# A change to a kernel

A Trainium2 kernel in raw Bass. Each change is traced through the code before it is run; then its result is given, and at the end why.

## The inputs

From the reference program:

~~~python
kernel_name = 'mk_seq_postln_d1_jaxref_r4_91b065'
~~~

The reference program's inputs, by name, type and shape:

~~~text
L0_attn_hidden_states: float32 [8, 1024, 256]
L0_attn_Wq: float32 [256, 256]
L0_attn_bq: float32 [256]
L0_attn_Wk: float32 [256, 256]
L0_attn_bk: float32 [256]
L0_attn_Wv: float32 [256, 256]
L0_attn_bv: float32 [256]
L0_attn_Wo: float32 [256, 256]
L0_attn_bo: float32 [256]
L0_ffn_ln1_g: float32 [256]
L0_ffn_ln1_b: float32 [256]
L0_ffn_w1: float32 [1024, 256]
L0_ffn_b1: float32 [1024]
L0_ffn_ln2_g: float32 [1024]
L0_ffn_ln2_b: float32 [1024]
L0_ffn_w2: float32 [256, 1024]
L0_ffn_b2: float32 [256]
~~~

## The kernel

This version passes the check below. Parts that the changes do not touch are left out, as marked.

~~~python
from contextlib import ExitStack
import concourse.bass as bass
from concourse import mybir
F32 = mybir.dt.float32
F32R = mybir.dt.float32r
ALU = mybir.AluOpType
ACT = mybir.ActivationFunctionType
AX = mybir.AxisListType
P = 128
ATTN_EPS = 1e-6
LN_EPS = 1e-5
SCALE_FLOOR = 1e-5
class Uses:
    def __init__(self, first, bank, banks):
        self.first, self.bank, self.banks, self.k = first, bank, banks, 0
    def take(self):
        k = self.k
        self.k += 1
        return self.first + k, (self.bank + k) % self.banks
class Half:
    def __init__(self, n, lap=0):
        self.n, self.lap, self.par = n, lap, n % 2
    def at(self, per_half, k=0):
        return per_half * self.n + k + 2 * per_half * self.lap
    def ahead(self, d):
        return Half(self.n + d, self.lap)
def block_kernel(nc, x, Wq, bq, Wk, bk, Wv, bv, Wo, bo, ln1_g, ln1_b, w1, b1, ln2_g, ln2_b, w2, b2, out):
    B, S, E = x.shape
    HID = w1.shape[0]
    HEADS = 16
    HD = E // HEADS
    TOK = 512
    NH = B * S // TOK
    NT = TOK // P
    EC = E // P
    HC = HID // P
    HB = P // HD
    AW = P + HB
    VW = P + 4
    assert S == 2 * TOK and EC == 2 and HC == 8 and NT == 4 and NH % 2 == 0 and NH >= 6
    T_PRO, M_PRO, F_PRO = 23, 2 * NT, 2 * EC
    T_AT, M_AT, F_AT = [T_PRO], [M_PRO], [F_PRO]
    for n in range(NH + 1):
        near, late = n < NH - 2, n >= 1
# ... lines 45 to 47 left out
    T_PER, M_PER, F_PER = T_AT[3] - T_AT[2], M_AT[3] - M_AT[2], F_AT[3] - F_AT[2]
    assert (2 * T_PER) % 3 == 0 and M_PER % 2 == 0 and F_PER % 2 == 0
    def t_uses(h):
        return Uses(T_AT[h.n] + 2 * T_PER * h.lap, T_AT[h.n] % 3, 3)
    def m_uses(h):
        return Uses(M_AT[h.n] + 2 * M_PER * h.lap, M_AT[h.n] % 2, 2)
    def f_uses(h):
        return Uses(F_AT[h.n] + 2 * F_PER * h.lap, F_AT[h.n] % 2, 2)
    def after(eng, sem, count):
        if not isinstance(count, int) or count > 0:
            eng.wait_ge(sem, count)
    x_v = x.rearrange("b s e -> (b s) e").rearrange("(n p t) e -> p n t e", p=P, t=NT)
    out_v = out.rearrange("b s e -> (b s) e").rearrange("(n p t) e -> p n t e", p=P, t=NT)
    with ExitStack() as ctx:
        def sb(name, shape, dt=F32):
            return ctx.enter_context(nc.sbuf_tensor(name, shape, dt))
        def sem(name):
            return ctx.enter_context(nc.semaphore(name))
        T = [ctx.enter_context(nc.psum_tensor(f"T{i}", [P, 512], F32)) for i in range(3)]
        M = [ctx.enter_context(nc.psum_tensor(f"M{i}", [P, 512], F32)) for i in range(2)]
        F = [ctx.enter_context(nc.psum_tensor(f"F{i}", [P, 512], F32)) for i in range(2)]
        state = ctx.enter_context(nc.psum_tensor("state", [P, 512], F32))
# ... lines 70 to 82 left out
        VEC = {"bq": (0, EC), "g1": (EC, EC), "c1": (2 * EC, EC), "b1": (3 * EC, HC),
               "g2": (3 * EC + HC, HC), "c2": (3 * EC + 2 * HC, HC)}
        NV = 3 * EC + 3 * HC
# ... lines 86 to 88 left out
        minus_bq = sb("minus_bq", [P, EC])
# ... lines 90 to 107 left out
        xt_hi = sb("xt_hi", [P, EC, TOK], F32R)
        xt_lo = sb("xt_lo", [P, EC, TOK], F32R)
# ... lines 110 to 124 left out
        exp_q = z[:].rearrange("p t e -> p (t e)").rearrange("p (c s) -> p c s", c=EC)
        ht_hi, ht_lo = at_hi, at_lo
# ... lines 127 to 130 left out
        y2 = sb("y2", [P, 2, NT, E])
# ... lines 132 to 141 left out
        st3 = sb("st3", [P, NT, 6])
        mv3 = sb("mv3", [P, NT, 2])
        var3 = sb("var3", [P, NT])
        r3 = sb("r3", [P, NT])
# ... lines 146 to 148 left out
        shift3 = sb("shift3", [P, NT])
# ... lines 150 to 165 left out
        f_filled = sem("f_filled")
        x_hi_made = sem("x_hi_made")
        relu_q_made = sem("relu_q_made")
        relu_k_made = sem("relu_k_made")
        exp_q_made = sem("exp_q_made")
        q_made = sem("q_made")
# ... lines 172 to 182 left out
        z_made = sem("z_made")
        h_hi_made = sem("h_hi_made")
        gelu_made = sem("gelu_made")
        g_hi_made = sem("g_hi_made")
        g_odd_made = sem("g_odd_made")
        g_lo_made = sem("g_lo_made")
        ln2_step = sem("ln2_step")
        r2_made = sem("r2_made")
        y2_step = sem("y2_step")
        r3_made = sem("r3_made")
        out_made = sem("out_made")
        out_free = [sem("out_free_0"), sem("out_free_1")]
        def vcol(name, k):
            return vec[:, VEC[name][0] + k:VEC[name][0] + k + 1]
        def f32(ap):
            return ap.bitcast(F32)
        block = ctx.enter_context(nc.Block())
        @block.sync
        def _(sp):
            def load_x(h):
                sp.dma_start(x_in[:, h.par], x_v[:, h.at(1)]).then_inc(x_loaded[h.par], 16)
            load_x(Half(0))
            for i, w in enumerate([Wq, Wk, Wv]):
                dst = w_raw[i][:, 0:EC, :]
                sp.dma_start(dst, w.rearrange("(c p) e -> p c e", p=P)).then_inc(w_loaded[i], 16)
            for name, v in (("bq", bq), ("g1", ln1_g), ("c1", ln1_b), ("b1", b1), ("g2", ln2_g), ("c2", ln2_b)):
                at, n = VEC[name]
                sp.dma_start(vec_rows[at:at + n, :], v.rearrange("(c p) -> c p", p=P)).then_inc(vec_loaded, 16)
            sp.dma_start(bk_row[:], bk.rearrange("(a e) -> a e", a=1)).then_inc(rows_loaded, 16)
            for dst, v in ((bv_all, bv), (bo_all, bo), (b2_all, b2)):
                sp.dma_start(dst[:], v.rearrange("(a e) -> a e", a=1).to_broadcast([P, E])).then_inc(rows_loaded, 16)
            sp.dma_start(w1_raw.rearrange("p a (b e) -> p (a b) e", e=E),
                         w1.rearrange("(j p) e -> p j e", p=P)).then_inc(ffn_loaded[0], 16)
            sp.dma_start(w2_raw.rearrange("p (c a) e -> p c (a e)", c=EC),
                         w2.rearrange("(c p) h -> p c h", p=P)).then_inc(ffn_loaded[1], 16)
            sp.dma_start(w_raw[3][:, 0:EC, :], Wo.rearrange("(c p) e -> p c e", p=P)).then_inc(w_loaded[3], 16)
            load_x(Half(1))
            for n in (0, 1):
                sp.wait_ge(t_filled, X_TURNED[n])
                sp.wait_ge(x_bo_made, n + 1)
                load_x(Half(n + 2))
            def half(h):
                if h.n + 4 < NH:
                    sp.wait_ge(t_filled, T_AT[h.n] + 2 * T_PER * h.lap)
                    sp.wait_ge(x_bo_made, h.at(1, 3))
                    load_x(h.ahead(4))
                if h.n >= 2:
                    store(h.ahead(-2))
            def store(h):
                sp.wait_ge(out_made, h.at(NT, NT))
                sp.dma_start(out_v[:, h.at(1)], y2[:, h.par]).then_inc(out_free[h.par], 16)
            half(Half(0))
            half(Half(1))
            with sp.Fori(0, LAPS) as lap:
                half(Half(2, lap))
                half(Half(3, lap))
            for n in TAIL:
                half(Half(n))
            store(Half(NH - 2))
            store(Half(NH - 1))
            for par in (0, 1):
                sp.wait_ge(out_free[par], 16 * (NH // 2 + 1))
        @block.gpsimd
        def _(pool):
# ... lines 247 to 262 left out
            def rows_plus_bo(h):
                pool.wait_ge(x_loaded[h.par], 16 * (h.n // 2 + 1) + 16 * h.lap)
                pool.tensor_tensor(x_bo[:, h.par], x_in[:, h.par], bo_all[:, None, :].to_broadcast([P, NT, E]),
                                   ALU.add).then_inc(x_bo_made, 1)
            pool.wait_ge(rows_loaded, 64)
            rows_plus_bo(Half(0))
            rows_plus_bo(Half(1))
            def power2(h):
                pool.wait_ge(ln2_step, h.at(NT + 2, NT + 2))
                pool.tensor_tensor(r2[:], var2[:], minus_half[:, 0:NT], ALU.pow).then_inc(r2_made, 1)
                pool.wait_ge(r2_made, h.at(2, 1))
                pool.tensor_tensor(r2_step[:], r2[:], step[:, 1:2].to_broadcast([P, NT]), ALU.mult).then_inc(r2_made, 1)
            def power3(h):
                pool.wait_ge(y2_step, h.at(3 * NT + 1, 3 * NT + 1))
                after(pool, out_made, h.at(NT))
                pool.tensor_tensor(r3[:], var3[:], minus_half[:, 0:NT], ALU.pow).then_inc(r3_made, 1)
                pool.wait_ge(r3_made, h.at(3, 1))
                pool.tensor_tensor(mean_r3[:], mv3[:, :, 0], r3[:], ALU.mult).then_inc(r3_made, 1)
                pool.wait_ge(r3_made, h.at(3, 2))
                pool.tensor_tensor(shift3[:], mean_r3[:], minus_ones[:], ALU.mult).then_inc(r3_made, 1)
            def half(h):
                pool.wait_ge(ln1_step, h.at(2 * NT + 2, 2 * NT + 2))
                pool.tensor_tensor(r1[:, 1], var1[:, 1], minus_half[:, 0:NT], ALU.pow).then_inc(r1_made, 1)
                pool.tensor_tensor(r1[:, 0], var1[:, 0], minus_half[:, 0:NT], ALU.pow).then_inc(r1_made, 1)
                pool.wait_ge(r1_made, h.at(4, 2))
                pool.tensor_tensor(mean_r1[:], mv1[:, :, 0], r1[:, 0], ALU.mult).then_inc(r1_made, 1)
                pool.wait_ge(r1_made, h.at(4, 3))
                pool.tensor_tensor(shift1[:], mean_r1[:], minus_ones[:], ALU.mult).then_inc(r1_made, 1)
                pool.wait_ge(r1_made, h.at(4, 4))
                if h.n >= 1:
                    power2(h.ahead(-1))
                if h.n < NH - 2:
                    rows_plus_bo(h.ahead(2))
                for t in range(NT):
                    pool.tensor_scalar(x1_e[:, h.par, t], y1[:, t], r1[:, 0, t:t + 1], shift1[:, t:t + 1],
                                       ALU.mult, ALU.add).then_inc(x1_made, 1)
                pool.wait_ge(x1_made, h.at(NT, NT))
                pool.tensor_tensor(x1_e[:, h.par], x1_e[:, h.par], e_all[:, None, :].to_broadcast([P, NT, E]),
                                   ALU.add).then_inc(x1_e_made, 1)
                if h.n >= 1:
                    power3(h.ahead(-1))
            pool.wait_ge(prep, PREP_END)
            half(Half(0))
            half(Half(1))
            with pool.Fori(0, LAPS) as lap:
                half(Half(2, lap))
                half(Half(3, lap))
            for n in TAIL:
                half(Half(n))
            power2(Half(NH - 1))
            power3(Half(NH - 1))
        @block.tensor
        def _(pe):
            def turn(tu, tiles):
                u, bank = tu.take()
                after(pe, t_drained, u - 2)
                for at, src in tiles:
                    mm = pe.transpose(T[bank][:, at * P:at * P + P], src, ident[:])
                mm.then_inc(t_filled, 1)
            def turn_x(h, tu):
                pe.wait_ge(x_loaded[h.par], 16 * (h.n // 2 + 1) + 16 * h.lap)
                for c in range(EC):
                    turn(tu, [(t, x_in[:, h.par, t, c * P:c * P + P]) for t in range(NT)])
            def project_q(h, c, fu):
                _, bank = fu.take()
                if h.n >= 3:
                    pe.wait_ge(gelu_made, h.ahead(-3).at(HC, HC - EC + c + 1))
                elif h.n >= 1:
                    pe.wait_ge(q_made, (h.n - 1) * EC + c + 1)
                k = 0
                for ec in range(EC):
                    for w, xt in ((wq_hi, xt_hi), (wq_hi, xt_lo), (wq_lo, xt_hi)):
                        mm = pe.matmul(F[bank][:], w[:, ec, c * P:c * P + P], xt[:, ec],
                                       start=(k == 0), stop=(k == 3 * EC - 1))
                        k += 1
                mm.then_inc(f_filled, 1)
            def project_kv(t, mu):
                u, bank = mu.take()
                after(pe, m_drained, u - 1)
                k = 0
                for ec in range(EC):
                    for xt, w in ((xt_hi, wkv_hi), (xt_lo, wkv_hi), (xt_hi, wkv_lo)):
                        pe.matmul(M[bank][:], xt[:, ec, t * P:t * P + P], w[:, ec], start=(k == 0), stop=False)
                        k += 1
                pe.matmul(M[bank][:, 0:E], ones_r[:], bk_hi[:], start=False, stop=False)
                pe.matmul(M[bank][:, 0:E], ones_r[:], bk_lo[:], start=False, stop=True).then_inc(m_filled, 1)
            def sum_state(h, kv_drained):
                if h.par == 0 and h.n >= 2:
                    pe.wait_ge(kv_made, (h.n // 2) * 2 * EC + 2 * EC * h.lap)
                pe.wait_ge(m_drained, kv_drained)
                for t in range(NT):
                    for c in range(EC):
                        first = h.par == 0 and t == 0
                        last = h.par == 1 and t == NT - 1
                        mm = pe.matmul(state[:, c * AW:c * AW + P + 1], k_sb[:, t, c * P:c * P + P],
                                       v_sb[:, t, c, 0:P + 1], start=first and c == 0, stop=last,
                                       skip_group_check=True)
                if h.par == 1:
                    mm.then_inc(state_summed, 1)
            def attend(h, t, tu):
                if t == 0:
                    pe.wait_ge(kv_made, (h.n // 2 + 1) * 2 * EC + 2 * EC * h.lap)
                    pe.wait_ge(q_made, h.at(EC, EC))
                u, bank = tu.take()
                pe.wait_ge(t_drained, u - 2)
                for c in range(EC):
                    mm = pe.matmul(T[bank][:, c * AW:c * AW + AW], q_t[:, h.par, c, t * P:t * P + P],
                                   kv[:, c], start=True, stop=True)
                mm.then_inc(t_filled, 1)
            def project_o(t, mu):
                u, bank = mu.take()
                pe.wait_ge(m_drained, u - 1)
                k = 0
                for ec in range(EC):
                    for a, w in ((at_hi, wo_hi), (at_lo, wo_hi), (at_hi, wo_lo)):
                        mm = pe.matmul(M[bank][:, 0:E], a[:, ec, t * P:t * P + P], w[:, ec],
                                       start=(k == 0), stop=(k == 3 * EC - 1))
                        k += 1
                mm.then_inc(m_filled, 1)
            def turn_gelu(h, part, t, tu):
                pe.wait_ge(gelu_made, h.at(HC, part * 4 + 4))
                turn(tu, [(i, g[:, part * 4 + i, t * P:t * P + P]) for i in range(4)])
            def feed_1(h, j, fu):
                _, bank = fu.take()
                if j >= EC:
                    pe.wait_ge(gelu_made, h.at(HC, j - 1))
                elif h.n < NH - 2:
                    pe.wait_ge(q_made, h.ahead(2).at(EC, j + 1))
                else:
                    pe.wait_ge(gelu_made, h.ahead(-1).at(HC, HC - EC + j + 1))
                k = 0
                for ec in range(EC):
                    for part in (ht_hi, ht_lo):
                        mm = pe.matmul(F[bank][:], w1_t[:, ec, j * P:j * P + P], part[:, ec],
                                       start=(k == 0), stop=(k == 2 * EC - 1))
                        k += 1
                mm.then_inc(f_filled, 1)
            def feed_2(h, t, mu):
                u, bank = mu.take()
                pe.wait_ge(g_lo_made, h.at(HC, HC))
                pe.wait_ge(m_drained, u - 1)
                for j in range(HC):
                    for part in (g_hi, g_lo):
                        mm = pe.matmul(M[bank][:, 0:E], part[:, h.par, j, t * P:t * P + P], w2_t[:, j],
                                       start=(j == 0 and part is g_hi), stop=(j == HC - 1 and part is g_lo))
                mm.then_inc(m_filled, 1)
            pe.wait_ge(setup_made, 10)
            tu, mu, fu = Uses(0, 0, 3), Uses(0, 0, 2), Uses(0, 0, 2)
            def turn_square(i):
                pe.wait_ge(w_loaded[i], 16)
                turn(tu, [(ec * EC + oc, w_raw[i][:, oc, ec * P:ec * P + P]) for ec in range(EC) for oc in range(EC)])
# ... lines 414 to 466 left out
            mm.then_inc(t_filled, 1)
            assert tu.k == T_PRO and mu.k == M_PRO and fu.k == F_PRO
            def half(h):
                tu, mu, fu = t_uses(h), m_uses(h), f_uses(h)
                near, late = h.n < NH - 2, h.n >= 1
                if near:
                    pe.wait_ge(t_drained, tu.first - (NT if late else 0))
                for pair in range(EC):
                    if near:
                        project_q(h.ahead(2), pair, fu)
                    attend(h, 2 * pair, tu)
                    attend(h, 2 * pair + 1, tu)
                attn_drained = tu.first + tu.k
                if near:
                    project_kv(0, mu)
                pe.wait_ge(t_drained, attn_drained)
                for c in range(EC):
                    turn(tu, [(t, attn[:, t, c * P:c * P + P]) for t in range(NT)])
                a_turned = tu.first + tu.k
                if late:
                    turn_gelu(h.ahead(-1), 1, 0, tu)
                    turn_gelu(h.ahead(-1), 1, 1, tu)
                if near:
                    project_kv(1, mu)
                pe.wait_ge(t_drained, a_turned)
                for t in range(NT):
                    project_o(t, mu)
                if late:
                    turn_gelu(h.ahead(-1), 1, 2, tu)
                    turn_gelu(h.ahead(-1), 1, 3, tu)
                if near:
                    for t in range(2, NT):
                        project_kv(t, mu)
                    sum_state(h.ahead(2), mu.first + mu.k)
                if late:
                    feed_2(h.ahead(-1), 0, mu)
                pe.wait_ge(z_made, h.at(NT, NT))
                for c in range(EC):
                    turn(tu, [(t, z[:, t, c * P:c * P + P]) for t in range(NT)])
                h_turned = tu.first + tu.k
                if late:
                    feed_2(h.ahead(-1), 1, mu)
                pe.wait_ge(t_drained, h_turned)
                for j in range(HC):
                    feed_1(h, j, fu)
                    if late and j in (1, 3):
                        feed_2(h.ahead(-1), 2 + j // 2, mu)
                    if j == 2 and h.n < NH - 3:
                        turn_x(h.ahead(3), tu)
                    if j >= 4:
                        turn_gelu(h, 0, j - 4, tu)
            half(Half(0))
            half(Half(1))
# ... lines 520 to 525 left out
            for t in range(NT):
                turn_gelu(Half(NH - 1), 1, t, tu)
            for t in range(NT):
                feed_2(Half(NH - 1), t, mu)
        @block.scalar
        def _(act):
            def hi_parts(sem_made, dst, tu, scale=None):
                for c in range(EC):
                    u, bank = tu.take()
                    act.wait_ge(t_filled, u + 1)
                    act.activation(dst[:, c], T[bank][:], ACT.Identity,
                                   scale=1.0 if scale is None else vcol(scale, c)).then_inc(sem_made, 1)
            def exps_q(h, fu):
                for c in range(EC):
                    u, bank = fu.take()
                    act.wait_ge(f_filled, u + 1)
                    after(act, q_made, h.ahead(-1).at(EC, c + 1))
                    act.activation(exp_q[:, c], F[bank][:], ACT.Relu, scale=-1.0,
                                   bias=minus_bq[:, c:c + 1]).then_inc(relu_q_made, 1)
                    act.wait_ge(relu_q_made, h.at(EC, c + 1))
                    act.activation(exp_q[:, c], exp_q[:, c], ACT.Exp, scale=-1.0).then_inc(exp_q_made, 1)
            def keys_values(h, t, mu):
                u, bank = mu.take()
                act.wait_ge(m_filled, u + 1)
                act.activation(v_sb[:, t, :, 0:P], M[bank][:, E:2 * E].rearrange("p (c m) -> p c m", c=EC),
                               ACT.Identity)
                after(act, m_drained, u - 1)
                act.activation(exp_k[:, t % 2], M[bank][:, 0:E], ACT.Relu, scale=-1.0,
                               bias=ones[:, 0:1]).then_inc(relu_k_made, 1)
                act.wait_ge(relu_k_made, h.at(NT, t + 1))
                act.activation(exp_k[:, t % 2], exp_k[:, t % 2], ACT.Exp, scale=-1.0).then_inc(exp_k_made, 1)
            def make_out(h):
                act.wait_ge(r3_made, h.at(3, 3))
                for t in range(NT):
                    act.activation(y2[:, h.par, t], y2[:, h.par, t], ACT.Identity, scale=r3[:, t:t + 1],
                                   bias=shift3[:, t:t + 1]).then_inc(out_made, 1)
            tu, mu, fu = Uses(0, 0, 3), Uses(0, 0, 2), Uses(0, 0, 2)
            def weight_hi(dst):
                u, bank = tu.take()
                act.wait_ge(t_filled, u + 1)
                act.activation(dst, T[bank][:].rearrange("p (c e) -> p c e", c=EC),
                               ACT.Identity).then_inc(w_hi_made, 1)
            act.wait_ge(setup_made, 10)
            weight_hi(wq_hi[:])
            weight_hi(wkv_hi[:, :, 0:E])
            weight_hi(wkv_hi[:, :, E:2 * E])
            tu.take()
            hi_parts(x_hi_made, xt_hi, tu)
            act.wait_ge(prep, PREP_VEC)
            exps_q(Half(0), fu)
            for t in range(NT):
                keys_values(Half(0), t, mu)
            tu.take()
            weight_hi(wo_hi[:])
            for _ in range(8):
                tu.take()
            hi_parts(x_hi_made, xt_hi, tu)
            exps_q(Half(1), fu)
            for t in range(NT):
                keys_values(Half(1), t, mu)
            hi_parts(x_hi_made, xt_hi, tu)
            act.wait_ge(prep, PREP_END)
            def half(h):
                tu, mu, fu = t_uses(h), m_uses(h), f_uses(h)
                near, late = h.n < NH - 2, h.n >= 1
                for t in range(NT):
                    tu.take()
                if near:
                    exps_q(h.ahead(2), fu)
                    keys_values(h.ahead(2), 0, mu)
                hi_parts(a_hi_made, at_hi, tu)
                if late:
                    for t in range(NT):
                        tu.take()
                if near:
                    keys_values(h.ahead(2), 1, mu)
                for t in range(NT):
                    mu.take()
                if near:
                    keys_values(h.ahead(2), 2, mu)
                    keys_values(h.ahead(2), 3, mu)
                if h.n >= 2:
                    make_out(h.ahead(-2))
                act.activation(table[:, 0:1], ones[:, 0:1], ACT.Gelu)
                hi_parts(h_hi_made, ht_hi, tu, scale="g1")
                for j in range(HC):
                    u, bank = fu.take()
                    act.wait_ge(f_filled, u + 1)
                    if late and j % 4 == 0:
                        act.wait_ge(g_lo_made, h.ahead(-1).at(HC, j + 4))
                    act.activation(g[:, j], F[bank][:], ACT.Gelu, scale=step[:, 0:1],
                                   bias=b1_all[:, j:j + 1]).then_inc(gelu_made, 1)
                    if j % 2 == 1:
                        act.wait_ge(gelu_made, h.at(HC, j))
                        act.activation(g_hi[:, h.par, j - 1], g[:, j - 1], ACT.Identity,
                                       scale=vcol("g2", j - 1)).then_inc(g_hi_made, 1)
                    if j == 4 and h.n < NH - 3:
                        hi_parts(x_hi_made, xt_hi, tu)
                if h.n < NH - 3:
                    act.activation(table[:, 1:2], ones[:, 0:1], ACT.Exp)
            half(Half(0))
            half(Half(1))
            with act.Fori(0, LAPS) as lap:
                half(Half(2, lap))
                half(Half(3, lap))
            for n in TAIL:
                half(Half(n))
            make_out(Half(NH - 2))
            make_out(Half(NH - 1))
        @block.vector
        def _(dve):
            def lo_parts(sem_made, made, hi, lo, tu, scale=None):
                for c in range(EC):
                    u, bank = tu.take()
                    dve.wait_ge(sem_made, made + c + 1)
                    if scale is None:
                        ins = dve.tensor_tensor(lo[:, c], T[bank][:], f32(hi[:, c]), ALU.subtract)
                    else:
                        ins = dve.scalar_tensor_tensor(lo[:, c], T[bank][:], vcol(scale, c), f32(hi[:, c]),
                                                       ALU.mult, ALU.subtract)
                    ins.then_inc(t_drained, 1)
            def make_q(h, c, fu):
                _, bank = fu.take()
                dve.wait_ge(exp_q_made, h.at(EC, c + 1))
                dve.scalar_tensor_tensor(q_t[:, h.par, c], F[bank][:], bq_plus_1[:, c:c + 1], exp_q[:, c],
                                         ALU.add, ALU.max).then_inc(q_made, 1)
            def make_k(h, t, mu):
                _, bank = mu.take()
                dve.wait_ge(exp_k_made, h.at(NT, t + 1))
                dve.tensor_tensor(k_sb[:, t], exp_k[:, t % 2], M[bank][:, 0:E], ALU.max).then_inc(m_drained, 1)
            def carry_wait():
                dve.memset(unused[:, 3:4], 0.0)
            def make_kv(h):
                done = (h.n // 2) + h.lap
                dve.wait_ge(state_summed, done + 1)
                sums = state[:, 0:EC * AW].rearrange("p (c w) -> p c w", c=EC)
                dve.tensor_copy(k_sum[:], sums[:, :, P:P + 1]).then_inc(state_step, 1)
                dve.wait_ge(state_step, 3 * done + 1)
                for c in range(EC):
                    dve.scalar_tensor_tensor(kv_raw[:, c], bv_all[:, c * P:c * P + P], k_sum[:, c],
                                             state[:, c * AW:c * AW + P], ALU.mult, ALU.add).then_inc(state_step, 1)
                dve.wait_ge(state_step, 3 * done + 3)
                for c in range(EC):
                    dve.tensor_tensor(kv[:, c, 0:P], kv_raw[:, c], head_mask[:].rearrange("p h m -> p (h m)"),
                                      ALU.mult).then_inc(kv_made, 1)
                    dve.tensor_scalar(kv[:, c, P:AW], head_mask[:, :, 0], k_sum[:, c], None,
                                      ALU.mult).then_inc(kv_made, 1)
            def attn_sums(bank):
                return T[bank][:, 0:EC * AW].rearrange("p (c w) -> p c w", c=EC)
            def make_attn(h, tu):
                for pair in range(0, NT, 2):
                    tiles = [(t, *tu.take()) for t in (pair, pair + 1)]
                    for t, u, bank in tiles:
                        dve.wait_ge(t_filled, u + 1)
                        dve.tensor_scalar(den[:, t].rearrange("p (c h) -> p c h", c=EC), attn_sums(bank)[:, :, P:AW],
                                          ATTN_EPS, None, ALU.add).then_inc(attn_step, 1)
                    for i, (t, u, bank) in enumerate(tiles):
                        dve.wait_ge(attn_step, h.at(2 * NT, 2 * pair + 1 + i))
                        dve.reciprocal(inv_den[:, t], den[:, t]).then_inc(attn_step, 1)
                    for i, (t, u, bank) in enumerate(tiles):
                        dve.wait_ge(attn_step, h.at(2 * NT, 2 * pair + 3 + i))
                        dve.tensor_tensor(attn[:, t].rearrange("p (c h m) -> p c h m", c=EC, h=HB),
                                          attn_sums(bank)[:, :, 0:P].rearrange("p c (h m) -> p c h m", h=HB),
                                          inv_den[:, t].rearrange("p (c h) -> p c h", c=EC)[:, :, :, None]
                                          .to_broadcast([P, EC, HB, HD]), ALU.mult).then_inc(t_drained, 1)
            def gelu_stats(part, t, tu):
                u, bank = tu.take()
                dve.wait_ge(t_filled, u + 1)
                dve.bn_stats(st2[:, t, part], T[bank][:]).then_inc(t_drained, 1)
            def gelu_moments(h, stats_drained):
                dve.wait_ge(t_drained, stats_drained)
                after(dve, r2_made, h.at(2, 0))
                carry_wait()
                for t in range(NT):
                    dve.bn_aggr(mv2[:, t], st2[:, t].rearrange("p a s -> p (a s)")).then_inc(ln2_step, 1)
                dve.wait_ge(ln2_step, h.at(NT + 2, NT))
                dve.tensor_scalar(var2[:], mv2[:, :, 1], LN_EPS, None, ALU.add).then_inc(ln2_step, 1)
                dve.tensor_scalar(minus_mean2[:], mv2[:, :, 0], -1.0, None, ALU.mult).then_inc(ln2_step, 1)
            def make_y1(h, mu):
                dve.wait_ge(x_bo_made, h.at(1, 1))
                after(dve, x1_made, h.at(NT, 0))
                for t in range(NT + 1):
                    if t < NT:
                        u, bank = mu.take()
                        dve.wait_ge(m_filled, u + 1)
                        dve.tensor_tensor(y1[:, t], M[bank][:, 0:E], x_bo[:, h.par, t], ALU.add).then_inc(m_drained, 1)
                    if t >= 1:
                        dve.wait_ge(m_drained, u if t < NT else u + 1)
                        dve.bn_stats(st1[:, t - 1], y1[:, t - 1]).then_inc(ln1_step, 1)
                dve.wait_ge(ln1_step, h.at(2 * NT + 2, NT))
                carry_wait()
                for t in range(NT):
                    dve.bn_aggr(mv1[:, t], st1[:, t]).then_inc(ln1_step, 1)
                dve.wait_ge(ln1_step, h.at(2 * NT + 2, 2 * NT))
                dve.tensor_scalar(var1[:, 0], mv1[:, :, 1], LN_EPS, None, ALU.add).then_inc(ln1_step, 1)
                dve.tensor_scalar(var1[:, 1], mv1[:, :, 1], 1.0 + LN_EPS, LN_EPS * LN_EPS, ALU.mult,
                                  ALU.add).then_inc(ln1_step, 1)
            def make_z(h):
                dve.wait_ge(r1_made, h.at(4, 1))
                for t in range(NT):
                    dve.tensor_scalar(z[:, t], y1[:, t], mv1[:, t, 0:1], r1[:, 1, t:t + 1], ALU.subtract,
                                      ALU.mult).then_inc(z_made, 1)
            def drain_f(h, t, mu):
                u, bank = mu.take()
                if t == 0:
                    dve.wait_ge(ln2_step, h.at(NT + 2, NT + 2))
                    dve.wait_ge(out_free[h.par], 16 * (h.n // 2 + 1) + 16 * h.lap)
                dve.wait_ge(m_filled, u + 1)
                dve.scalar_tensor_tensor(y2[:, h.par, t], c_all[:], minus_mean2[:, t:t + 1], M[bank][:, 0:E],
                                         ALU.mult, ALU.add).then_inc(m_drained, 1)
                return u
            def make_y2(h, t, drained):
                if t == 0:
                    dve.wait_ge(r2_made, h.at(2, 2))
                    dve.wait_ge(x1_e_made, h.at(1, 1))
                dve.wait_ge(m_drained, drained + 1)
                dve.scalar_tensor_tensor(y2[:, h.par, t], y2[:, h.par, t], r2_step[:, t:t + 1], x1_e[:, h.par, t],
                                         ALU.mult, ALU.add).then_inc(y2_step, 1)
            def y2_moments(h):
                Y = 3 * NT + 1
                for t in range(NT):
                    dve.wait_ge(y2_step, h.at(Y, t + 1))
                    dve.bn_stats(st3[:, t], y2[:, h.par, t]).then_inc(y2_step, 1)
                after(dve, r3_made, h.at(3, 0))
                dve.wait_ge(y2_step, h.at(Y, 2 * NT))
                carry_wait()
                for t in range(NT):
                    dve.bn_aggr(mv3[:, t], st3[:, t]).then_inc(y2_step, 1)
                dve.wait_ge(y2_step, h.at(Y, 3 * NT))
                dve.tensor_scalar(var3[:], mv3[:, :, 1], LN_EPS, None, ALU.add).then_inc(y2_step, 1)
            def make_g_lo(h, j):
                if j % 2 == 0:
                    dve.wait_ge(g_hi_made, h.at(HC // 2, j // 2 + 1))
                else:
                    dve.wait_ge(gelu_made, h.at(HC, j + 1))
                    dve.tensor_scalar(g_hi[:, h.par, j], g[:, j], vcol("g2", j), None,
                                      ALU.mult).then_inc(g_odd_made, 1)
                    dve.wait_ge(g_odd_made, h.at(HC // 2, j // 2 + 1))
                dve.scalar_tensor_tensor(g_lo[:, h.par, j], g[:, j], vcol("g2", j), f32(g_hi[:, h.par, j]), ALU.mult,
                                         ALU.subtract).then_inc(g_lo_made, 1)
            steps = [0]
            def done(ins):
                steps[0] += 1
                ins.then_inc(prep, 1)
            def settled():
                dve.wait_ge(prep, steps[0])
            tu, mu, fu = Uses(0, 0, 3), Uses(0, 0, 2), Uses(0, 0, 2)
            def weight_lo(n, hi, lo):
                u, bank = tu.take()
                dve.wait_ge(w_hi_made, n)
                dve.tensor_tensor(lo, T[bank][:].rearrange("p (c e) -> p c e", c=EC), f32(hi),
                                  ALU.subtract).then_inc(t_drained, 1)
# ... lines 778 to 846 left out
            dve.scalar_tensor_tensor(b1_all[:], T[bank][:, 0:HC], step[:, 0:1], vec[:, VEC["b1"][0]:VEC["b1"][0] + HC],
                                     ALU.mult, ALU.add).then_inc(t_drained, 1)
            for i in range(2):
                done(dve.tensor_scalar(pick[:, i], ones[0:2, :], ident[0:2, i:i + 1], None, ALU.mult))
# ... lines 851 to 857 left out
            dve.scalar_tensor_tensor(e_all[:], T[bank][:, E:2 * E], step[:, 1:2], b2_all[:], ALU.mult,
                                     ALU.add).then_inc(t_drained, 1)
            dve.wait_ge(t_drained, u + 1)
            for par in (0, 1):
                dve.memset(unused[:, par:par + 1], 0.0).then_inc(out_free[par], 16)
            done(dve.memset(unused[:, 2:3], 0.0))
            assert steps[0] == PREP_END and tu.k == T_PRO
            def half(h):
                tu, mu, fu = t_uses(h), m_uses(h), f_uses(h)
                near, late = h.n < NH - 2, h.n >= 1
                make_attn(h, tu)
                if near:
                    make_q(h.ahead(2), 0, fu)
                    make_k(h.ahead(2), 0, mu)
                lo_parts(a_hi_made, h.at(EC), at_hi, at_lo, tu)
                if late:
                    gelu_stats(1, 0, tu)
                    gelu_stats(1, 1, tu)
                if near:
                    make_k(h.ahead(2), 1, mu)
                    make_q(h.ahead(2), 1, fu)
                make_y1(h, mu)
                if late:
                    gelu_stats(1, 2, tu)
                    gelu_stats(1, 3, tu)
                stats_drained = tu.first + tu.k
                if near:
                    make_k(h.ahead(2), 2, mu)
                make_z(h)
                if near:
                    make_k(h.ahead(2), 3, mu)
                if late:
                    gelu_moments(h.ahead(-1), stats_drained)
                if near and h.par == 1:
                    make_kv(h.ahead(2))
                drained = []
                if late:
                    drained.append(drain_f(h.ahead(-1), 0, mu))
                lo_parts(h_hi_made, h.at(EC), ht_hi, ht_lo, tu, scale="g1")
                if late:
                    drained.append(drain_f(h.ahead(-1), 1, mu))
                    make_y2(h.ahead(-1), 0, drained[0])
                for j in range(HC):
                    make_g_lo(h, j)
                    if late and j in (1, 3):
                        t = 2 + j // 2
                        drained.append(drain_f(h.ahead(-1), t, mu))
                        make_y2(h.ahead(-1), t - 1, drained[t - 1])
                    if late and j == 4:
                        make_y2(h.ahead(-1), 3, drained[3])
                        y2_moments(h.ahead(-1))
                    if j == 4 and h.n < NH - 3:
                        lo_parts(x_hi_made, h.ahead(3).at(EC), xt_hi, xt_lo, tu)
                    if j >= 4:
                        gelu_stats(0, j - 4, tu)
            half(Half(0))
            half(Half(1))
            with dve.Fori(0, LAPS) as lap:
                half(Half(2, lap))
                half(Half(3, lap))
            for n in TAIL:
                half(Half(n))
            last = Half(NH - 1)
            tu, mu = t_uses(Half(NH)), m_uses(Half(NH))
            for t in range(NT):
                gelu_stats(1, t, tu)
            gelu_moments(last, tu.first + tu.k)
            drained = [drain_f(last, 0, mu)]
            for t in range(1, NT):
                drained.append(drain_f(last, t, mu))
                make_y2(last, t - 1, drained[t - 1])
            make_y2(last, NT - 1, drained[NT - 1])
            y2_moments(last)
PREP_VEC = 5
PREP_BK = 7
PREP_ABS = 10
PREP_TERN1 = 15
PREP_TERN2 = 18
PREP_END = 22
X_TURNED = (6, 18)
LAPS = 5
TAIL = (12, 13, 14, 15)
_INS = ['L0_attn_hidden_states', 'L0_attn_Wq', 'L0_attn_bq', 'L0_attn_Wk', 'L0_attn_bk', 'L0_attn_Wv', 'L0_attn_bv',
        'L0_attn_Wo', 'L0_attn_bo', 'L0_ffn_ln1_g', 'L0_ffn_ln1_b', 'L0_ffn_w1', 'L0_ffn_b1', 'L0_ffn_ln2_g',
        'L0_ffn_ln2_b', 'L0_ffn_w2', 'L0_ffn_b2']
def kernel(**inputs):
# ... lines 944 to 949 left out
    for name in _INS:
        a = _np.ascontiguousarray(inputs[name])
        arrays[f"in_{name}"] = a
        args.append(nc.dram_tensor(f"in_{name}", a.shape, _mybir.dt.from_np(a.dtype), kind="ExternalInput").ap())
    shape = inputs['L0_attn_hidden_states'].shape
    args.append(nc.dram_tensor("out_0", shape, _mybir.dt.float32, kind="ExternalOutput").ap())
# ... lines 956 to 959 left out
~~~

## The check

Each version is built for the chip and then run in the instruction-level simulator with its race detector on. The run must end, and the outputs must be finite and agree with the reference within bounds. A version can fail by a data race, a semaphore race, a deadlock, NaN or inf, wrong values, a read of memory that it has not written, or a refusal by the build. The simulator fills memory that was never written with NaN and refuses most reads of bytes that still belong to an earlier tile.

## Change 1, to the kernel above

~~~diff
--- before.py
+++ after.py
@@ -299,8 +299,8 @@
                 pool.wait_ge(x1_made, h.at(NT, NT))
                 pool.tensor_tensor(x1_e[:, h.par], x1_e[:, h.par], e_all[:, None, :].to_broadcast([P, NT, E]),
                                    ALU.add).then_inc(x1_e_made, 1)
-                if h.n >= 1:
-                    power3(h.ahead(-1))
+                if h.n >= 2:
+                    power3(h.ahead(-2))
             pool.wait_ge(prep, PREP_END)
             half(Half(0))
             half(Half(1))
@@ -310,6 +310,7 @@
             for n in TAIL:
                 half(Half(n))
             power2(Half(NH - 1))
+            power3(Half(NH - 2))
             power3(Half(NH - 1))
         @block.tensor
         def _(pe):
@@ -471,11 +472,9 @@
                 near, late = h.n < NH - 2, h.n >= 1
                 if near:
                     pe.wait_ge(t_drained, tu.first - (NT if late else 0))
-                for pair in range(EC):
-                    if near:
-                        project_q(h.ahead(2), pair, fu)
-                    attend(h, 2 * pair, tu)
-                    attend(h, 2 * pair + 1, tu)
+                    project_q(h.ahead(2), 0, fu)
+                for t in range(NT):
+                    attend(h, t, tu)
                 attn_drained = tu.first + tu.k
                 if near:
                     project_kv(0, mu)
@@ -483,27 +482,29 @@
                 for c in range(EC):
                     turn(tu, [(t, attn[:, t, c * P:c * P + P]) for t in range(NT)])
                 a_turned = tu.first + tu.k
+                if near:
+                    project_kv(1, mu)
+                    project_q(h.ahead(2), 1, fu)
                 if late:
                     turn_gelu(h.ahead(-1), 1, 0, tu)
-                    turn_gelu(h.ahead(-1), 1, 1, tu)
-                if near:
-                    project_kv(1, mu)
                 pe.wait_ge(t_drained, a_turned)
                 for t in range(NT):
                     project_o(t, mu)
                 if late:
-                    turn_gelu(h.ahead(-1), 1, 2, tu)
-                    turn_gelu(h.ahead(-1), 1, 3, tu)
+                    for t in range(1, NT):
+                        turn_gelu(h.ahead(-1), 1, t, tu)
                 if near:
                     for t in range(2, NT):
                         project_kv(t, mu)
-                    sum_state(h.ahead(2), mu.first + mu.k)
+                    kv_drained = mu.first + mu.k
                 if late:
                     feed_2(h.ahead(-1), 0, mu)
                 pe.wait_ge(z_made, h.at(NT, NT))
                 for c in range(EC):
                     turn(tu, [(t, z[:, t, c * P:c * P + P]) for t in range(NT)])
                 h_turned = tu.first + tu.k
+                if near:
+                    sum_state(h.ahead(2), kv_drained)
                 if late:
                     feed_2(h.ahead(-1), 1, mu)
                 pe.wait_ge(t_drained, h_turned)
@@ -535,15 +536,14 @@
                     act.wait_ge(t_filled, u + 1)
                     act.activation(dst[:, c], T[bank][:], ACT.Identity,
                                    scale=1.0 if scale is None else vcol(scale, c)).then_inc(sem_made, 1)
-            def exps_q(h, fu):
-                for c in range(EC):
-                    u, bank = fu.take()
-                    act.wait_ge(f_filled, u + 1)
-                    after(act, q_made, h.ahead(-1).at(EC, c + 1))
-                    act.activation(exp_q[:, c], F[bank][:], ACT.Relu, scale=-1.0,
-                                   bias=minus_bq[:, c:c + 1]).then_inc(relu_q_made, 1)
-                    act.wait_ge(relu_q_made, h.at(EC, c + 1))
-                    act.activation(exp_q[:, c], exp_q[:, c], ACT.Exp, scale=-1.0).then_inc(exp_q_made, 1)
+            def exps_q(h, c, fu):
+                u, bank = fu.take()
+                act.wait_ge(f_filled, u + 1)
+                after(act, q_made, h.ahead(-1).at(EC, c + 1))
+                act.activation(exp_q[:, c], F[bank][:], ACT.Relu, scale=-1.0,
+                               bias=minus_bq[:, c:c + 1]).then_inc(relu_q_made, 1)
+                act.wait_ge(relu_q_made, h.at(EC, c + 1))
+                act.activation(exp_q[:, c], exp_q[:, c], ACT.Exp, scale=-1.0).then_inc(exp_q_made, 1)
             def keys_values(h, t, mu):
                 u, bank = mu.take()
                 act.wait_ge(m_filled, u + 1)
@@ -554,11 +554,11 @@
                                bias=ones[:, 0:1]).then_inc(relu_k_made, 1)
                 act.wait_ge(relu_k_made, h.at(NT, t + 1))
                 act.activation(exp_k[:, t % 2], exp_k[:, t % 2], ACT.Exp, scale=-1.0).then_inc(exp_k_made, 1)
-            def make_out(h):
-                act.wait_ge(r3_made, h.at(3, 3))
-                for t in range(NT):
-                    act.activation(y2[:, h.par, t], y2[:, h.par, t], ACT.Identity, scale=r3[:, t:t + 1],
-                                   bias=shift3[:, t:t + 1]).then_inc(out_made, 1)
+            def make_out(h, t):
+                if t == 0:
+                    act.wait_ge(r3_made, h.at(3, 3))
+                act.activation(y2[:, h.par, t], y2[:, h.par, t], ACT.Identity, scale=r3[:, t:t + 1],
+                               bias=shift3[:, t:t + 1]).then_inc(out_made, 1)
             tu, mu, fu = Uses(0, 0, 3), Uses(0, 0, 2), Uses(0, 0, 2)
             def weight_hi(dst):
                 u, bank = tu.take()
@@ -572,7 +572,8 @@
             tu.take()
             hi_parts(x_hi_made, xt_hi, tu)
             act.wait_ge(prep, PREP_VEC)
-            exps_q(Half(0), fu)
+            for c in range(EC):
+                exps_q(Half(0), c, fu)
             for t in range(NT):
                 keys_values(Half(0), t, mu)
             tu.take()
@@ -580,7 +581,8 @@
             for _ in range(8):
                 tu.take()
             hi_parts(x_hi_made, xt_hi, tu)
-            exps_q(Half(1), fu)
+            for c in range(EC):
+                exps_q(Half(1), c, fu)
             for t in range(NT):
                 keys_values(Half(1), t, mu)
             hi_parts(x_hi_made, xt_hi, tu)
@@ -591,7 +593,7 @@
                 for t in range(NT):
                     tu.take()
                 if near:
-                    exps_q(h.ahead(2), fu)
+                    exps_q(h.ahead(2), 0, fu)
                     keys_values(h.ahead(2), 0, mu)
                 hi_parts(a_hi_made, at_hi, tu)
                 if late:
@@ -599,13 +601,12 @@
                         tu.take()
                 if near:
                     keys_values(h.ahead(2), 1, mu)
+                    exps_q(h.ahead(2), 1, fu)
                 for t in range(NT):
                     mu.take()
                 if near:
                     keys_values(h.ahead(2), 2, mu)
                     keys_values(h.ahead(2), 3, mu)
-                if h.n >= 2:
-                    make_out(h.ahead(-2))
                 act.activation(table[:, 0:1], ones[:, 0:1], ACT.Gelu)
                 hi_parts(h_hi_made, ht_hi, tu, scale="g1")
                 for j in range(HC):
@@ -619,8 +620,10 @@
                         act.wait_ge(gelu_made, h.at(HC, j))
                         act.activation(g_hi[:, h.par, j - 1], g[:, j - 1], ACT.Identity,
                                        scale=vcol("g2", j - 1)).then_inc(g_hi_made, 1)
-                    if j == 4 and h.n < NH - 3:
+                    if j == 3 and h.n < NH - 3:
                         hi_parts(x_hi_made, xt_hi, tu)
+                    if j % 2 == 1 and h.n >= 2:
+                        make_out(h.ahead(-2), j // 2)
                 if h.n < NH - 3:
                     act.activation(table[:, 1:2], ones[:, 0:1], ACT.Exp)
             half(Half(0))
@@ -630,8 +633,9 @@
                 half(Half(3, lap))
             for n in TAIL:
                 half(Half(n))
-            make_out(Half(NH - 2))
-            make_out(Half(NH - 1))
+            for n in (NH - 2, NH - 1):
+                for t in range(NT):
+                    make_out(Half(n), t)
         @block.vector
         def _(dve):
             def lo_parts(sem_made, made, hi, lo, tu, scale=None):
@@ -870,30 +874,31 @@
                     make_q(h.ahead(2), 0, fu)
                     make_k(h.ahead(2), 0, mu)
                 lo_parts(a_hi_made, h.at(EC), at_hi, at_lo, tu)
+                if near:
+                    make_k(h.ahead(2), 1, mu)
                 if late:
                     gelu_stats(1, 0, tu)
-                    gelu_stats(1, 1, tu)
-                if near:
-                    make_k(h.ahead(2), 1, mu)
+                if near:
                     make_q(h.ahead(2), 1, fu)
                 make_y1(h, mu)
                 if late:
-                    gelu_stats(1, 2, tu)
-                    gelu_stats(1, 3, tu)
+                    for t in range(1, NT):
+                        gelu_stats(1, t, tu)
                 stats_drained = tu.first + tu.k
                 if near:
                     make_k(h.ahead(2), 2, mu)
                 make_z(h)
                 if near:
                     make_k(h.ahead(2), 3, mu)
+                drained = []
                 if late:
                     gelu_moments(h.ahead(-1), stats_drained)
+                    drained.append(drain_f(h.ahead(-1), 0, mu))
+                lo_parts(h_hi_made, h.at(EC), ht_hi, ht_lo, tu, scale="g1")
+                if h.n >= 2:
+                    y2_moments(h.ahead(-2))
                 if near and h.par == 1:
                     make_kv(h.ahead(2))
-                drained = []
-                if late:
-                    drained.append(drain_f(h.ahead(-1), 0, mu))
-                lo_parts(h_hi_made, h.at(EC), ht_hi, ht_lo, tu, scale="g1")
                 if late:
                     drained.append(drain_f(h.ahead(-1), 1, mu))
                     make_y2(h.ahead(-1), 0, drained[0])
@@ -903,11 +908,10 @@
                         t = 2 + j // 2
                         drained.append(drain_f(h.ahead(-1), t, mu))
                         make_y2(h.ahead(-1), t - 1, drained[t - 1])
-                    if late and j == 4:
+                    if j == 2 and h.n < NH - 3:
+                        lo_parts(x_hi_made, h.ahead(3).at(EC), xt_hi, xt_lo, tu)
+                    if late and j == 5:
                         make_y2(h.ahead(-1), 3, drained[3])
-                        y2_moments(h.ahead(-1))
-                    if j == 4 and h.n < NH - 3:
-                        lo_parts(x_hi_made, h.ahead(3).at(EC), xt_hi, xt_lo, tu)
                     if j >= 4:
                         gelu_stats(0, j - 4, tu)
             half(Half(0))
@@ -927,6 +931,7 @@
                 drained.append(drain_f(last, t, mu))
                 make_y2(last, t - 1, drained[t - 1])
             make_y2(last, NT - 1, drained[NT - 1])
+            y2_moments(Half(NH - 2))
             y2_moments(last)
 PREP_VEC = 5
 PREP_BK = 7
~~~

### Trace

1. The diff, in order.
- Pool: `power3` now trails by two halves, with an extra `power3(Half(NH - 2))` at the end (`y2_step`, `r3_made`, `var3`, `r3`).
- PE: `project_q` column 1 moves behind `project_kv(1)`. One second-part gelu turn comes before `project_o` and three after it. `sum_state` moves behind the z turns, with a saved `kv_drained`.
- ACT: `exps_q` takes one column and `make_out` one tile. x's `hi_parts` moves from j 4 to j 3, and `make_out(h-2)` goes to odd j.
- DVE: `make_k` 1 comes before the gelu stats, which split 1 and 3. `y2_moments` becomes `y2_moments(h-2)` after `lo_parts` of h. `make_kv` moves later, x's `lo_parts` goes to j 2, and `make_y2` 3 to j 5.
- DVE tail: `y2_moments(Half(NH - 2))` is added before `y2_moments(last)`.

2. Sizes. `LAPS = 5` covers halves 2 to 11 and `TAIL` covers 12 to 15, so NH = 16. No buffer changes, so space does not change. The operands are the old ones on the old engines.

3. Do the T takes agree in a middle half? PE fills attend 4, attn 2, gelu 1+3, z 2, x 2 (at j 2), gelu 4. DVE takes attn 4, `lo_parts` 2, stats 1+3, `lo_parts` 2, x 2 (j 2), stats 4. ACT skips 4, takes 2, skips 4, takes 2, then x 2 at j 3. The orders agree.

4. M and F takes. PE's M order is kv0, kv1, four o, kv2, kv3, f0 to f3. DVE drains it as k0, k1, y1 ×4, k2, k3, f0 to f3. ACT does kv0, kv1, four skips, kv2, kv3. F is q0, q1, then eight feeds on all three. `kv_drained` is first + 8, saved before `feed_2`, so `sum_state` waits exactly through kv3. These agree.

5. Can the moved `exps_q` column 1 damage `z`, which `exp_q` aliases? `make_q` 1 waits `exp_q_made` and stands in the DVE queue before `make_z`. PE's earlier z turn precedes the `project_q` whose `f_filled` ACT waits on. This closes.

6. Does later `sum_state` let `k_sb` or `v_sb` be overwritten? The next writers wait on `m_filled` from the next half's `project_kv`, issued behind `sum_state` on PE, where the Trainium skill's TensorE page says matmuls start and complete in program order. This closes.

7. Is there a cycle around `make_out`? ACT at j = 1 waits `r3_made` for h-2. Pool gives it after `y2_moments(h-2)`, which DVE reaches after `lo_parts` of h. That needs `h_hi_made`, which ACT posted before its j loop. `make_kv` comes after it on DVE, and its `state_summed` needs PE's `sum_state` just behind the z turns, whose `kv_drained` is posted by `make_k` 3, ahead on DVE. DVE's x `lo_parts` at j 2 waits for ACT's j 3, which needs `feed_1` 3; PE waits there for gelus 0 and 1, and its `feed_2` needs drains already queued ahead. No cycle is seen; the lines of `T_AT` and PE's loop are left out.

8. The old `power3(h-1)` wait also kept Pool from overwriting `r2_step` and `x1_e` while `make_y2(h-1)` read them. What holds now? In half h+1 Pool first waits on `ln1_step` of h+1 and `ln2_step` of h, both posted by DVE instructions queued behind `make_y2(h-1, 3)`. DVE is strict FIFO, so these reads stand ahead of the signalling instructions. No finding is rested on this.

9. `y2_step` in the loop. Each half contributes Y = 13: four `make_y2`, four `bn_stats`, four `bn_aggr`, one `var3`. In half 2, `make_y2(0)` has brought it to 4. `y2_moments(0)` takes it to 13 before `make_y2(1, 0)` increments it. In half 3, lap 0, it runs 17 to 26 likewise. Half 15 runs `y2_moments(13)` to 182 before `make_y2(14)`, which ends at 186. Every threshold names its own increments.

10. `y2_step` in the tail. After half 15 the count is 186. The tail issues four `make_y2(last, ...)` first, reaching 190, and only then `y2_moments(Half(NH - 2))`. Its base is 13 * 14 = 182, so its thresholds are 183 to 186, 190 and 194, and they assume moments directly after `make_y2(14)`. Four foreign increments stand in between.

11. DVE in that call. The four `bn_stats` into `st3` raise the count from 190 to 194. `dve.wait_ge(y2_step, h.at(Y, 2 * NT))` is a wait for 190, already met by `make_y2(15, 3)` without any of the four `bn_stats` having completed. `bn_aggr(mv3[:, t], st3[:, t])` then reads `st3` with no semaphore covering its writers. The memset of `carry_wait` stands between; the VectorE page reports one intervening op as removing the measured stale read, but also says that the pipeline DRAIN does not make a same-engine read-after-write safe. Next, `h.at(Y, 3 * NT)` = 194 is met by the last `bn_stats`, so `var3` reads `mv3` without waiting for any of the `bn_aggr` that raise the count from 194 to 198. No instruction stands between the last `bn_aggr` and that read.

12. Pool across engines. `power3(Half(14))` waits for `h.at(13, 13)` = 195. That value is reached at the first `bn_aggr`. `var3` is written by the increment to 199. Pool's `r3` power therefore reads `var3` while DVE still owes three `bn_aggr` and the `var3` write. Does another line hold it? `after(pool, out_made, h.at(NT))` asks for 56, the outputs through half 13, and says nothing of DVE. `mv3` in `mean_r3` has the same gap. Nothing closes it.

13. `y2_moments(last)` starts at 199: thresholds 196 to 199, 203, 207 and 208 fit again, since the total balances. The end therefore neither hangs nor overruns.

14. Weighing. The middle halves hold together. The tail puts `make_y2(15)` ahead of the moments of half 14, so three waits are satisfied four increments early. All increments come from DVE in fixed order, which makes this unordered memory access rather than competing increments. The missing DVE order on `st3` and `mv3` is met first, then Pool against `var3`. Wrong values in half 14 would follow, but the race detector should report before any comparison of outputs. The forecast is a data race.

Verdict before the run: it fails with a data race (chance of passing: 4 in 100).

### Result

The version failed with a data race.

~~~text
RaceCondition: Single-core race (core 0)
READ(st3) without proper synchronization with prior op WRITE(st3) which is DVE instruction #1486, but this READ is only synchronized with DVE instructions through #1485.
Prior Instruction I-5600 : DVE BNStats wait:S[y2_step]>=183 out=[dt.float32@st3_set:[[24, 128], [1, 6]]] in=[dt.float32@y2_set:[[2048, 128], [1, 256]]]  update:S[y2_step]++1
Current Instruction I-5610 : DVE BNStatsAggregate out=[dt.float32@mv3_set:[[8, 128], [1, 2]]] in=[dt.float32@st3_set:[[24, 128], [1, 6]]]  update:S[y2_step]++1
~~~

## Trying a fix

Steps 10 and 11 found this fault. `h.at(Y, 2 * NT)` for half 14 is 190, which `make_y2(last, 3)` already reaches, so `I-5610` reads `st3` without covering DVE #1486, the `BNStats` with wait 183. The moments must stand before the first `make_y2(last, ...)`.

~~~diff
--- before.py
+++ after.py
@@ -928,9 +928,9 @@
             gelu_moments(last, tu.first + tu.k)
             drained = [drain_f(last, 0, mu)]
+            y2_moments(Half(NH - 2))
             for t in range(1, NT):
                 drained.append(drain_f(last, t, mu))
                 make_y2(last, t - 1, drained[t - 1])
             make_y2(last, NT - 1, drained[NT - 1])
-            y2_moments(Half(NH - 2))
             y2_moments(last)
 PREP_VEC = 5
~~~

The moments of half 14 now start at 186 and end at 195, so 190, 194 and Pool's 195 count their own writers. `make_y2(last, ...)` then reaches 199, the count at which `y2_moments(last)` expects to start. `drain_f(last, 0, mu)` writes the other half of `y2`. The moved call needs `r3_made` at 42, given by `power3` of half 13 before Pool waits on the tail, so no cycle arises. The remaining risk is a hazard later in the tail that the race hid. Chance of passing: 93 in 100.

The patched version passed the check.

The run confirms that the simulator finds no race and accepts the outputs; the patched version was not run on a chip. The patch cures the fault and keeps the lag of two halves. It gives up issuing `make_y2(last, ...)` and the last three `drain_f` calls ahead of half 14's moments. "The moments must stand before" is too strong: a separate semaphore for the moments would also serve. No other printed place needs mending.

## Why change 1 failed

A threshold short of the total, on a count shared by two kinds of work, holds only for an issue order that puts the work it means within that count. The rule, that a wait must count the writer's own increment or one that is ordered after it, comes from the code and the message. Before the change, `y2_moments` directly followed the last `make_y2` of its half.

On a chip, the reported pair has the `carry_wait` memset between, which the VectorE page reports as removing the measured stale read. `var3` reading `mv3` has nothing between, and Pool could read `var3` unordered, so harm is likely (not run).

The trace in hindsight. The forecast was right, and steps 10 and 11 decided it. The recount agrees, including 195 for Pool and 196 to 199, 203, 207 and 208 for the last half. Step 4 is false in one point: DVE does not take the eight feeds of F, since its `fu` goes to `make_q` alone and takes only q0 and q1. This is harmless, because `f_uses(h)` sets the count afresh in each half. Step 14's "Wrong values in half 14 would follow" was a guess (not run). Step 12's second fault, Pool at 195 before `var3` at 199, was not reached by the failing run. In the patched version the write of `var3` for half 14 itself brings the count to 195. The pass settles steps 7 and 8 for the simulator only; step 7 rested partly on left-out lines.

To carry over. When a change moves one stage past another that increments the same semaphore, recount every absolute threshold on that semaphore in the loop and separately in the tail, where the issue order may differ.
